# Cross-attention pipeline: key/query rotation moved to GpSimd, a third transposed key/query buffer, row-max transpose moved to another PSUM bank, and engine programs reordered

A Trainium2 kernel in raw Bass, reviewed for correctness before it was run.

## The reference

~~~python
import numpy as np
import jax
import jax.numpy as jnp
def _softmax(x, axis=-1):
    return jax.nn.softmax(x, axis=axis)
def _gelu(x):
    return jax.nn.gelu(x, approximate=True)
def _silu(x):
    return jax.nn.silu(x)
def _sigmoid(x):
    return jax.nn.sigmoid(x)
def _layernorm(x, axis=-1, eps=1e-05):
    m = jnp.mean(x, axis=axis, keepdims=True)
    v = jnp.var(x, axis=axis, keepdims=True)
    return (x - m) / jnp.sqrt(v + eps)
def _scatter_add(tgt, idx, src, axis=0):
    return tgt.at[idx].add(src)
def _segment_sum(src, seg, n):
    return jax.ops.segment_sum(src, seg, n)
kernel_name = 'mk_xattn_ffn_d1_seqx_r8_d59c8d'
def setup_inputs(seed: int=0):
    np.random.seed(seed)
    _w = jnp.asarray
    def _rec_inputs():
        import jax
        import jax.numpy as jnp
        _rk = jax.random.key(seed)
        x = 7.22e-05 + 1 * jax.random.normal(jax.random.fold_in(_rk, 1), (64, 64, 256), jnp.float32)
        _lenS = 64 - jax.random.randint(jax.random.fold_in(_rk, 7), (64,), 0, max(1, 64 // 4) + 1, jnp.int32)
        _lenS2 = 64 - jax.random.randint(jax.random.fold_in(_rk, 8), (64,), 0, max(1, 64 // 4) + 1, jnp.int32)
        _ctx_1024P = jax.random.normal(jax.random.fold_in(_rk, 11), (64, 16, 128), jnp.float32)
        _ctx_1024c = jax.random.dirichlet(jax.random.fold_in(_rk, 511), 0.3 * jnp.ones((16,), jnp.float32), (64, 64))
        _ctx_1024t = jnp.einsum('bsk,bkd->bsd', _ctx_1024c, _ctx_1024P)
        _ctx_1024t = _ctx_1024t * jax.lax.rsqrt(jnp.mean(jnp.square(_ctx_1024t)) + 1e-12) * 0.953939
        ctx_1024 = -1.39393e-06 + 0.999914 * (_ctx_1024t + 0.3 * jax.random.normal(jax.random.fold_in(_rk, 611), (64, 64, 128), jnp.float32))
        fside_BxSx2_0 = jax.random.uniform(jax.random.fold_in(_rk, 12), (64, 64, 2), jnp.float32, 0.0, 0.999707)
        return (x, ctx_1024, fside_BxSx2_0)
    x, ctx_1024, fside_BxSx2_0 = _rec_inputs()
    def _L0_xattn_setup():
        import jax, jax.numpy as jnp
        import numpy as np
        DIM = 256
        CTX_DIM = 128
        N_HEADS = 32
        HEAD_DIM = DIM // N_HEADS
        POS_DIM = 2
        B, N, CTXN = (2, 256, 256)
        ROPE_BASE = 10000.0
        def apply_axial_rope(x, pos):
            b, n, h, d = x.shape
            p = pos.shape[-1]
            dpa = d // p
            half = dpa // 2
            freqs = ROPE_BASE ** (-jnp.arange(half, dtype=x.dtype) / half)
            ang = pos[..., :, None] * freqs
            cos = jnp.cos(ang)[:, :, None, :, :]
            sin = jnp.sin(ang)[:, :, None, :, :]
            xr = x.reshape(b, n, h, p, half, 2)
            x1, x2 = (xr[..., 0], xr[..., 1])
            out = jnp.stack([x1 * cos - x2 * sin, x1 * sin + x2 * cos], axis=-1)
            return out.reshape(b, n, h, d)
        key = jax.random.key(seed)
        ks = jax.random.split(key, 8)
        x = jax.random.normal(ks[0], (B, N, DIM), jnp.float32)
        ctx = jax.random.normal(ks[1], (B, CTXN, CTX_DIM), jnp.float32)
        pos_map = jax.random.uniform(ks[2], (B, N, POS_DIM), jnp.float32)
        ctx_pos_map = jax.random.uniform(ks[3], (B, CTXN, POS_DIM), jnp.float32)
        Wq = jax.random.normal(ks[4], (DIM, DIM), jnp.float32) / np.sqrt(DIM)
        Wkv = jax.random.normal(ks[5], (CTX_DIM, 2 * DIM), jnp.float32) / np.sqrt(CTX_DIM)
        Wout = jax.random.normal(ks[6], (DIM, DIM), jnp.float32) / np.sqrt(DIM)
        bout = jnp.zeros((DIM,), jnp.float32)
        return {'x': x, 'ctx': ctx, 'pos_map': pos_map, 'ctx_pos_map': ctx_pos_map, 'Wq': Wq, 'Wkv': Wkv, 'Wout': Wout, 'bout': bout}
    _L0_xattn_all = _L0_xattn_setup()
    _L0_xattn_in = {k: v for k, v in _L0_xattn_all.items() if k in ('Wq', 'Wkv', 'Wout', 'bout')}
    del _L0_xattn_all
    def _L0_ffn_setup():
        import jax, jax.numpy as jnp
        import numpy as np
        TOP_K = 2
        key = jax.random.key(seed)
        ks = jax.random.split(key, 5)
        B, T, D, E, H = (4, 256, 256, 8, 176)
        s = 1.0 / np.sqrt(D)
        sh = 1.0 / np.sqrt(H)
        return {'x': jax.random.normal(ks[0], (B, T, D), dtype=jnp.float32), 'Wg': jax.random.normal(ks[1], (E, D), dtype=jnp.float32) * s, 'W1': jax.random.normal(ks[2], (E, H, D), dtype=jnp.float32) * s, 'W2': jax.random.normal(ks[3], (E, H, D), dtype=jnp.float32) * s, 'W3': jax.random.normal(ks[4], (E, D, H), dtype=jnp.float32) * sh}
    _L0_ffn_all = _L0_ffn_setup()
    _L0_ffn_in = {k: v for k, v in _L0_ffn_all.items() if k in ('Wg', 'W1', 'W2', 'W3')}
    del _L0_ffn_all
    return {'x': x, 'ctx_1024': ctx_1024, 'fside_BxSx2_0': fside_BxSx2_0, 'L0_xattn_Wq': _L0_xattn_in['Wq'], 'L0_xattn_Wkv': _L0_xattn_in['Wkv'], 'L0_xattn_Wout': _L0_xattn_in['Wout'], 'L0_xattn_bout': _L0_xattn_in['bout'], 'L0_ffn_Wg': _L0_ffn_in['Wg'], 'L0_ffn_W1': _L0_ffn_in['W1'], 'L0_ffn_W2': _L0_ffn_in['W2'], 'L0_ffn_W3': _L0_ffn_in['W3']}
def reference(x, ctx_1024, fside_BxSx2_0, L0_xattn_Wq, L0_xattn_Wkv, L0_xattn_Wout, L0_xattn_bout, L0_ffn_Wg, L0_ffn_W1, L0_ffn_W2, L0_ffn_W3):
    import jax
    import jax.numpy as jnp
    def _L0_xattn_ref(x, ctx, pos_map, ctx_pos_map, Wq, Wkv, Wout, bout):
        import jax, jax.numpy as jnp
        import numpy as np
        DIM = 256
        CTX_DIM = 128
        N_HEADS = 32
        HEAD_DIM = DIM // N_HEADS
        POS_DIM = 2
        B, N, CTXN = (2, 256, 256)
        ROPE_BASE = 10000.0
        def apply_axial_rope(x, pos):
            b, n, h, d = x.shape
            p = pos.shape[-1]
            dpa = d // p
            half = dpa // 2
            freqs = ROPE_BASE ** (-jnp.arange(half, dtype=x.dtype) / half)
            ang = pos[..., :, None] * freqs
            cos = jnp.cos(ang)[:, :, None, :, :]
            sin = jnp.sin(ang)[:, :, None, :, :]
            xr = x.reshape(b, n, h, p, half, 2)
            x1, x2 = (xr[..., 0], xr[..., 1])
            out = jnp.stack([x1 * cos - x2 * sin, x1 * sin + x2 * cos], axis=-1)
            return out.reshape(b, n, h, d)
        b, n, _ = x.shape
        ctx_n = ctx.shape[1]
        q = (x @ Wq).reshape(b, n, N_HEADS, HEAD_DIM)
        k, v = jnp.split(ctx @ Wkv, 2, axis=-1)
        k = k.reshape(b, ctx_n, N_HEADS, HEAD_DIM)
        v = v.reshape(b, ctx_n, N_HEADS, HEAD_DIM)
        q = apply_axial_rope(q, pos_map)
        k = apply_axial_rope(k, ctx_pos_map)
        scale = 1.0 / np.sqrt(HEAD_DIM).astype(np.float32)
        logits = jnp.einsum('bqhd,bkhd->bhqk', q, k) * scale
        w = jax.nn.softmax(logits, axis=-1)
        attn = jnp.einsum('bhqk,bkhd->bqhd', w, v)
        attn = attn.reshape(b, n, N_HEADS * HEAD_DIM)
        return attn @ Wout + bout
    def _L0_ffn_ref(x, Wg, W1, W2, W3):
        import jax, jax.numpy as jnp
        import numpy as np
        TOP_K = 2
        E = Wg.shape[0]
        scores = jnp.einsum('btd,ed->bte', x, Wg)
        topk_s, topk_i = jax.lax.top_k(scores, TOP_K)
        probs = jax.nn.softmax(topk_s, axis=-1)
        onehot = (topk_i[..., None] == jnp.arange(E)).astype(x.dtype)
        w = jnp.einsum('btk,btke->bte', probs, onehot)
        y = jnp.zeros_like(x)
        for e in range(E):
            h = jax.nn.silu(jnp.einsum('btd,hd->bth', x, W1[e])) * jnp.einsum('btd,hd->bth', x, W2[e])
            y = y + w[..., e:e + 1] * jnp.einsum('bth,dh->btd', h, W3[e])
        return y
    x = x + _L0_xattn_ref(_layernorm(x, axis=-1), ctx_1024, fside_BxSx2_0, fside_BxSx2_0, L0_xattn_Wq, L0_xattn_Wkv, L0_xattn_Wout, L0_xattn_bout)
    x = x + _L0_ffn_ref(_layernorm(x, axis=-1), L0_ffn_Wg, L0_ffn_W1, L0_ffn_W2, L0_ffn_W3)
    return x
_drawn_inputs = setup_inputs
def setup_inputs(seed=0):
    import zlib
    import numpy as np
    out = dict(_drawn_inputs(seed))
    spreads = {'L0_xattn_bout': (0.0, 0.1)}
    factors = {}
    for name, (base, spread) in spreads.items():
        noise = np.random.default_rng([zlib.crc32(name.encode()), seed]).standard_normal(out[name].shape)
        drawn = base * np.exp(spread * noise) if base else spread * noise
        out[name] = jnp.asarray(drawn.astype(out[name].dtype))
    for name, factor in factors.items():
        out[name] = (out[name] * factor).astype(out[name].dtype)
    return out
~~~

## The kernel before

This version passed the check below.

Parts that the change does not touch are left out, as marked.

~~~python
import math
from contextlib import ExitStack
import numpy as np
import concourse.bass as bass
from concourse import mybir
P = 128
ALU = mybir.AluOpType
ACT = mybir.ActivationFunctionType
F32 = mybir.dt.float32
FR = mybir.dt.float32r
BF16 = mybir.dt.bfloat16
I32 = mybir.dt.int32
U32 = mybir.dt.uint32
AX_X = mybir.AxisListType.X
MAGIC = 1.5 * 2.0 ** 23
EPS = 1e-5
class Turn:
    def __init__(self, i, c, u=2):
        self.i, self.c, self.u = i, c, u
    def plus(self, d):
        return Turn(self.i, self.c + d, self.u)
    def times(self, m, d=0):
# ... lines 23 to 40 left out
def xattn_ffn_kernel(nc, x, ctx_in, pos, Wq, Wkv, Wout, bout, Wg, W1, W2, W3, out):
    B, N, D = x.shape
    CD = ctx_in.shape[2]
    E, H, _ = W1.shape
    TOKENS = B * N
    T = TOKENS // P
    KC = D // P
    HEADS, HD = 32, 8
    RG = 4
    GH = 4
    GW = GH * HD
    TR = 4
    SCALE = float(np.float32(1.0) / np.sqrt(np.float32(HD)))
    HA = 96
    HB = H - HA
    OVER = HA - HB
    RC = TOKENS + P
    NBLK = 2 * TOKENS // P + E - 1
    SPARE = E - 1
    NPAIR = T + 6
    RW = D + 1
    NOWHERE = 1 << 20
# ... lines 63 to 67 left out
    routed = nc.dram_tensor("routed_rows", (E * RC + SPARE * P, RW), F32, kind="Internal").ap()
    results = nc.dram_tensor("result_rows", (2 * TOKENS, D), F32, kind="Internal").ap()
    with ExitStack() as es:
        def sb(name, shape, dt=F32):
            return es.enter_context(nc.sbuf_tensor(name, shape, dt))
        def sem(name):
            return es.enter_context(nc.semaphore(name))
        ps_s = es.enter_context(nc.psum_tensor("logit_banks", [P, RG * 512], F32))
        ps_qkv = es.enter_context(nc.psum_tensor("qkv_banks", [P, 1024], F32))
        ps_nd = es.enter_context(nc.psum_tensor("bank6", [P, 512], F32))
        ps_tr = es.enter_context(nc.psum_tensor("bank7", [P, 512], F32))
        banks = [ps_s[:, n * 512:(n + 1) * 512] for n in range(RG)] + [ps_qkv[:, 0:512], ps_qkv[:, 512:1024],
                                                                       ps_nd, ps_tr]
        ps_q, ps_a, ps_rank = ps_qkv[:, 0:D], ps_qkv[:, D:D + E], ps_qkv[:, D + E:D + 2 * E]
        ps_k, ps_v = ps_qkv[:, 512:768], ps_qkv[:, 768:1024]
        xres = sb("xres", [P, T, D])
        exp_i = sb("exp_i", [1, NBLK], I32)
        x_sb = sb("x_sb", [P, 2, D])
        ctx_sb = sb("ctx_sb", [P, 2, CD])
        xn = sb("xn", [P, 2, D])
        stats = sb("stats", [P, 2, 6])
        mv = sb("mv", [P, NPAIR, 2, 2])
        var_eps = sb("var_eps", [P, NPAIR, 2])
        rstd = sb("rstd", [P, NPAIR, 2])
# ... lines 92 to 94 left out
        minus_half = sb("minus_half", [P, 2])
        rope_a = sb("rope_a", [P, 512])
        negmax = sb("negmax", [P, 2, HEADS])
        mT = sb("mT", [HEADS, 2, P])
# ... lines 99 to 156 left out
        blk_exp = sb("blk_exp", [1, NBLK])
        blk_first = sb("blk_first", [1, NBLK])
        blk_row = sb("blk_row", [1, NBLK])
        cnt_i = sb("cnt_i", [1, E], I32)
        row_i = sb("row_i", [1, NBLK], I32)
        RB = 8
        xb = sb("xb", [P, RB, RW])
        act_h = sb("act_h", [P, 2, H])
        gated = sb("gated", [P, 2, H])
        blk_dest = sb("blk_dest", [P, RB], I32)
        wdiff = sb("wdiff", [P, T])
        wexp = sb("wexp", [P, T])
        wsum = sb("wsum", [P, T])
        wtop = sb("wtop", [P, 2, T])
        with ExitStack() as attention:
            def early(name, shape):
                return attention.enter_context(nc.sbuf_tensor(name, shape, F32))
            late = early("late", [P, 6144])
            mid = early("mid", [P, 4096])
            xT = early("xT", [P, TR, 3 * P])
        pT = late[:, 0:2048]
        vst = late[:, 2048:4096].rearrange("p (t v c) -> p t v c", t=2, c=32)
        qm = late[:, 4096:6144].rearrange("p (t c b h k) -> p t c b h k", t=2, c=KC, b=2, h=GH)
        km = mid[:, 0:1024].rearrange("p (c b h k) -> p c b h k", c=KC, b=2, h=GH)
        kqT = mid[:, 1024:2048].rearrange("p (t x n) -> p t x n", t=2, x=4)
        ms = mid[:, 2048:3072]
        rope_b, rot = mid[:, 3072:3584], mid[:, 3584:4096]
        w12_lo = sb("w12_lo", [P, E, KC, 2 * H], FR)
        w3_lo = sb("w3_lo", [HA, E, 2, D], FR)
        x_hi = sb("x_hi", [P, 2, D], FR)
        x_lo = sb("x_lo", [P, 2, D], FR)
        h_hi = sb("h_hi", [HA, 2, 2, P], FR)
        h_lo = sb("h_lo", [HA, 2, 2, P], FR)
        wqk_in = sem("wqk_in")
# ... lines 191 to 240 left out
        N_POOL_CONST, N_DVE_CONST, N_W = 9, 9, 2
        NWT = 2 * E * KC + E
        SLOT_BANKS = (0, 4, 4, 0, 4, 4, 0, 0, 4, 4, 0, 0)
        NWA = sum(SLOT_BANKS)
        NWB = NWT - 10
# ... lines 246 to 304 left out
        def pad_experts(eng, first, padded):
# ... lines 306 to 308 left out
            for n, reg in enumerate(counts):
                rows = eng.snap(reg, min_val=0, max_val=TOKENS)
                eng.dma_start(routed[bass.ds(rows + (first + n) * RC, P), :], pad_row[:]).then_inc(padded, 16)
        def last_weights(do_banks, stage, prepare=lambda: None):
            do_banks(range(NWA, NWA + 4))
# ... lines 314 to 318 left out
            do_banks(range(NWB + 4, NWT))
        def upto(value):
            return min(value, T) if isinstance(value, int) else value
        def upto2(value):
            return min(value, 2 * T) if isinstance(value, int) else value
        @block.sync
        def _(sp):
            def load_tile(t):
                wait_past(sp, xb_done, t.n - 1)
                wait_past(sp, xT_done, t.n - 1)
                sp.dma_start(x_sb[:, t.par, :], x_rows[bass.ds(t.times(P), P), :]).then_inc(in_tile[t.par], 16)
                sp.dma_start(ctx_sb[:, t.par, :], ctx_rows[bass.ds(t.times(P), P), :]).then_inc(in_tile[t.par], 16)
            load_tile(Turn(0, 0, TR))
            sp.dma_start(wg_raw[:], Wg).then_inc(wg_in, 16)
# ... lines 333 to 335 left out
            load_tile(Turn(0, 1, TR))
            sp.dma_start(bout_sb[:], bout.rearrange("(a n) -> a n", a=1).broadcast_to([P, D])).then_inc(w_in, 16)
            sp.dma_start(wout_sb[:, :, 0:D], Wout.rearrange("(c p) n -> p c n", p=P)).then_inc(w_in, 16)
            def load_ffn(c):
# ... lines 340 to 350 left out
            def send_max(t):
                sp.wait_ge(mT_sb, t.n + 1)
                wait_past(sp, st_done, t.times(2))
                for r in range(RG):
                    sp.dma_start(ms[32 * r:32 * r + 1, :].rearrange("a (g n) -> a g n", n=P),
                                 mT[8 * r:8 * r + 8, t.par, :]).then_inc(ms_in, 16)
            def body(do, t):
                do(send_max, t.plus(1))
# ... lines 359 to 398 left out
        def _(pool):
            nc.gpsimd.memset(minus_half[:], -0.5).then_inc(pool_const, 1)
            nc.gpsimd.memset(ident[:], 0.0).then_inc(pool_step, 1)
            nc.gpsimd.memset(mask32[:], 1.0).then_inc(pool_step, 1)
            nc.gpsimd.memset(tri[:], 1.0).then_inc(pool_step, 1)
            nc.gpsimd.memset(pad_row[:], 0.0).then_inc(pool_step, 1)
            pool.wait_ge(pool_step, 4)
            nc.gpsimd.affine_select(out=ident[:], in_=ident[:], compare_op=ALU.not_equal, fill=1.0, base=0,
                                    pattern=[[-1, P]], channel_multiplier=1).then_inc(pool_const, 1)
            nc.gpsimd.affine_select(out=mask32[:], in_=mask32[:], compare_op=ALU.is_ge, fill=0.0, base=0,
                                    pattern=[[-4, 32]], channel_multiplier=1).then_inc(pool_step, 1)
            pool.wait_ge(pool_step, 5)
            nc.gpsimd.affine_select(out=mask32[:], in_=mask32[:], compare_op=ALU.is_ge, fill=0.0, base=3,
                                    pattern=[[4, 32]], channel_multiplier=-1).then_inc(pool_const, 1)
            nc.gpsimd.affine_select(out=tri[:], in_=tri[:], compare_op=ALU.is_gt, fill=0.0, base=0,
                                    pattern=[[1, P]], channel_multiplier=-1).then_inc(pool_const, 1)
            nc.gpsimd.iota(dest_i[:], [[P, T], [TOKENS, 2]], base=0, channel_multiplier=1).then_inc(pool_const, 1)
            nc.gpsimd.iota(iota_ei[:], [[1, E]], base=0, channel_multiplier=0).then_inc(pool_const, 1)
            nc.gpsimd.iota(jrow_i[:], [[1, NBLK]], base=0, channel_multiplier=0).then_inc(pool_const, 1)
            nc.gpsimd.memset(pad_row[:, D:RW], float(NOWHERE)).then_inc(pool_const, 1)
            nc.gpsimd.memset(onesrow[:], 1.0).then_inc(pool_const, 1)
            def pair(t):
                j = t.c + 4
                kinds = slice(0 if t.plus(4).within(T) else 1, 2 if t.plus(-2).within(T) else 1)
                if kinds.start == 0:
                    pool.wait_ge(mv1_done, t.n + 5)
                if kinds.stop == 2:
                    pool.wait_ge(mv2_done, t.n - 1)
                nc.gpsimd.tensor_scalar(var_eps[:, j, kinds], mv[:, j, kinds, 1], EPS, None, ALU.add)\
                    .then_inc(eps_done, 1)
                nc.gpsimd.tensor_scalar(negmean[:, j, kinds], mv[:, j, kinds, 0], -1.0, None, ALU.mult)\
                    .then_inc(negmean_done, 1)
                pool.wait_ge(eps_done, j + 1)
                nc.gpsimd.tensor_tensor(rstd[:, j, kinds], var_eps[:, j, kinds], minus_half[:, kinds], ALU.pow)\
                    .then_inc(rstd_done, 1)
                pool.wait_ge(rstd_done, j + 1)
                if kinds.start == 0:
                    nc.gpsimd.tensor_tensor(std1[:, j:j + 1], var_eps[:, j, 0:1], rstd[:, j, 0:1], ALU.mult)\
                        .then_inc(std_done, 1)
                if kinds.stop == 2:
                    pool.wait_ge(negmean_done, j + 1)
                    nc.gpsimd.tensor_tensor(bias[:, j, 1:2], negmean[:, j, 1:2], rstd[:, j, 1:2], ALU.mult)\
                        .then_inc(bias_done, 1)
            def normalise_x(t):
                pool.wait_ge(negmean_done, t.n + 1)
                wait_past(pool, xT_done, t.n - 1)
                nc.gpsimd.tensor_scalar(xn[:, t.par, :], x_sb[:, t.par, :], negmean[:, t.n, 0:1],
                                        rstd[:, t.n, 0:1], ALU.add, ALU.mult).then_inc(xn_done, 1)
            def add_bias(t):
                pool.wait_ge(w_in, 16 * N_W)
                nc.gpsimd.tensor_tensor(xres[:, bass.ds(t.n, 1), :].rearrange("p a d -> p (a d)"),
                                        x_sb[:, t.par, :], bout_sb[:], ALU.add).then_inc(xb_done, 1)
            def mask_keys(t):
                pool.wait_ge(kqT_sb, t.n + 1)
                wait_past(pool, s_done, t.n)
                for c in range(KC):
                    nc.gpsimd.tensor_tensor(
                        km[:, c], kqT[:, t.par, KC + c].rearrange("p (b k) -> p b k", b=2).unsqueeze(2).broadcast_to(
                            [P, 2, GH, N]),
                        mask[:].unsqueeze(1).unsqueeze(3).broadcast_to([P, 2, GH, N]), ALU.mult).then_inc(km_done, 1)
            def scatter(t):
                pool.wait_ge(slot_done, t.n + 1)
                pool.wait_ge(x2c_done, t.n + 1)
                for k in range(2):
                    nc.gpsimd.indirect_dma_start(
                        routed[:, :], bass.IndirectOffsetOnAxis(ap=slots[:, t.slot(TR), k:k + 1], axis=0),
                        xs[:, t.slot(TR), k, :], None).then_inc(scattered[t.slot(TR)], 16)
            pool.wait_ge(dve_const, N_DVE_CONST)
            def body(do, t):
                if t.plus(4).within(T) or t.plus(-2).within(T):
                    pair(t)
                do(normalise_x, t.plus(4))
                do(add_bias, t.plus(4))
                do(mask_keys, t.plus(2))
                do(scatter, t.plus(-3))
            pipeline(body)
            def take_dest(b):
                pool.wait_ge(blk_in[b.slot(RB)], b.round(RB) * 16 + 16)
                wait_past(pool, y_out[b.slot(RB)], b.round(RB) * 16)
                apart(pool)
                nc.gpsimd.tensor_copy(blk_dest[:, b.slot(RB):b.slot(RB) + 1], xb[:, b.slot(RB), D:RW])\
                    .then_inc(dest_done, 1)
            def store_block(b):
                pool.wait_ge(y_copied, b.n + 1)
                pool.wait_ge(dest_done, b.n + 1)
                apart(pool)
                nc.gpsimd.indirect_dma_start(
                    results[:, :], bass.IndirectOffsetOnAxis(ap=blk_dest[:, b.slot(RB):b.slot(RB) + 1], axis=0),
                    y_sb[:, b.slot(RB), :], None, bounds_check=2 * TOKENS - 1, oob_is_err=False)\
                    .then_inc(y_out[b.slot(RB)], 16)
            pool.wait_ge(wt_sb, E * KC + E)
            for w3 in (w3_hi, w3_lo):
                nc.gpsimd.memset(w3[0:OVER, :, 1, :].bitcast(F32), 0.0).then_inc(w3_zero, 1)
            def ffn_body(do, b):
                do(take_dest, b)
# ... lines 494 to 496 left out
        def _(dve):
            V = nc.vector
# ... lines 499 to 505 left out
            def rope(t):
# ... lines 507 to 509 left out
                wait_past(dve, v_sb, t.n - 1)
                wait_past(dve, rot_done, t.n)
                cos = cos_t[:, t.n, :]
                qk = ps_qkv[:].rearrange("p (x f) -> p x f", x=2)[:, :, 0:D]
# ... lines 514 to 516 left out
                for i in range(2):
                    sn = sin_t[:, t.n, i, :]
                    o = rope_b.rearrange("p (x s i h c) -> p x s i h c", x=2, s=2 * RG, i=2, c=4)[:, :, :, i]
                    q = qk.rearrange("p x (s i h c) -> p x s i h c", s=2 * RG, i=2, c=4)[:, :, :, 1 - i]
                    for x in range(2):
                        ins = V.tensor_tensor(
                            o[:, x], q[:, x],
                            sn.unsqueeze(1).unsqueeze(1).broadcast_to([P, 2 * RG, GH, 4]), ALU.mult)
                ins.then_inc(rope_done, 1)
            def keep_gate(t):
                dve.wait_ge(std_done, t.n + 1)
                dve.wait_ge(gate_w_sb, 2)
                V.scalar_tensor_tensor(gate_x[:, t.slot(TR + 1), :], ps_a, std1[:, t.n:t.n + 1], gate_b[:],
                                       ALU.mult, ALU.add).then_inc(gate_x_done, 1)
            def rotate(t):
                dve.wait_ge(rope_done, t.n + 1)
                wait_past(dve, kqT_done, t.n)
                V.tensor_tensor(rot[:], rope_a[:], rope_b[:], ALU.add).then_inc(rot_done, 1)
            def peak(t):
                dve.wait_ge(s_done, t.n + 1)
                for half in range(2):
                    V.tensor_reduce(negmax[:, t.par, 16 * half:16 * half + 16],
                                    ps_s[:, 1024 * half:1024 * half + 1024].rearrange("p (h k) -> p h k", k=N),
                                    AX_X, ALU.max, negate=True).then_inc(max_done, 1)
            def invert_sums(t):
                dve.wait_ge(pv_done, t.times(2, 2))
                wait_past(dve, norm_done, t.n)
                V.reciprocal(rden[:], ps_nd[:, D:2 * D]).then_inc(rden_done, 1)
# ... lines 545 to 550 left out
            def residual(t):
                dve.wait_ge(out_done, t.n + 1)
                dve.wait_ge(xb_done, t.n + 1)
                V.tensor_tensor(row(t), ps_nd[:, 0:D], row(t), ALU.add).then_inc(x1_done, 1)
            def scores(t):
                dve.wait_ge(gate_x_done, t.n + 1)
# ... lines 557 to 569 left out
            def best_experts(t):
                dve.wait_ge(route_step, t.times(4, 1))
                V.max_index(idx8[:], top8[:, t.n, :], gate_s[:]).then_inc(route_step, 1)
            def mark_choices(t):
                dve.wait_ge(route_step, t.times(4, 2))
                V.tensor_tensor(onehot[:], iota_e[:].unsqueeze(1).broadcast_to([P, 2, E]),
                                idx8[:, 0:2].unsqueeze(2).broadcast_to([P, 2, E]), ALU.is_equal).then_inc(route_step, 1)
            def join_choices(t):
                dve.wait_ge(route_step, t.times(4, 3))
                wait_past(dve, rank_done, t.n)
                V.tensor_tensor(chosen[:], onehot[:, 0, :], onehot[:, 1, :], ALU.add).then_inc(top_done, 1)
            def place_tokens(t):
                dve.wait_ge(rank_done, t.n + 1)
                wait_past(dve, chosen_done, t.n)
                V.tensor_tensor(place[:], ps_rank, region[:], ALU.add).then_inc(rank_read, 1)
                V.tensor_tensor(seen[:], seen[:], chosen[:], ALU.add).then_inc(chosen_done, 1)
            def select_places(t):
                dve.wait_ge(rank_read, t.n + 1)
                V.tensor_tensor(place2[:], onehot[:], place[:].unsqueeze(1).broadcast_to([P, 2, E]), ALU.mult)\
                    .then_inc(route_step, 1)
            def set_slots(t):
                dve.wait_ge(route_step, t.times(4, 4))
                wait_past(dve, scattered[t.slot(TR)], t.round(TR) * 32)
                with nc.allow_low_precision(reason="sums of one row number and zeros"):
                    V.tensor_reduce(slots[:, t.slot(TR), :], place2[:], AX_X, ALU.add).then_inc(slot_done, 1)
            steps = [0]
            def step(ins):
# ... lines 597 to 615 left out
            def prepare():
                dve.wait_ge(wg_in, 16)
                step(V.tensor_reduce(wg_sum[:], wg_raw[:], AX_X, ALU.add))
                step(V.tensor_scalar(wg_mean[:], wg_sum[:], -1.0 / D, None, ALU.mult))
                V.tensor_scalar(wg_c[:], wg_raw[:], wg_mean[:, 0:1], None, ALU.add).then_inc(wg_centred, 1)
                dve.wait_ge(wqk_in, 32)
                def by_head(into, raw):
# ... lines 623 to 654 left out
                    V.tensor_tensor(lo, ps, hi.bitcast(F32), ALU.subtract).then_inc(wt_sb, 1)
            def body(do, t):
                do(residual, t.plus(-2))
                do(scores, t.plus(-2))
                do(stats_of_x1, t.plus(-2))
                do(rope, t.plus(2))
                do(mean_of_x1, t.plus(-2))
                do(keep_gate, t.plus(2))
                do(peak, t.plus(1))
                do(rotate, t.plus(2))
                do(best_scores, t.plus(-2))
                do(best_experts, t.plus(-2))
                do(mark_choices, t.plus(-2))
                do(join_choices, t.plus(-2))
                weights(t, 0)
                do(invert_sums, t.plus(-1))
                do(normalise_attn, t.plus(-1))
                do(place_tokens, t.plus(-2))
                do(select_places, t.plus(-2))
# ... lines 674 to 715 left out
            def split_xbT(b):
                dve.wait_ge(bT_hi, b.n + 1)
                V.tensor_tensor(x_lo[:, b.par, :], ps_tr[:, 0:D], x_hi[:, b.par, :].bitcast(F32), ALU.subtract).then_inc(bT_sb, 1)
            def copy_y(b):
                dve.wait_ge(y_done, b.n + 1)
# ... lines 721 to 728 left out
            dve.wait_ge(wexp_done, 1)
            V.tensor_scalar(wsum[:], wexp[:], 1.0, None, ALU.add).then_inc(wtop_done, 1)
            dve.wait_ge(wtop_done, 1)
            V.reciprocal(wtop[:, 0, :], wsum[:]).then_inc(wtop_done, 1)
# ... lines 733 to 735 left out
            def combine(i, u):
                dve.wait_ge(y_back[u], i * 32 + 32)
                wait_past(dve, o_done, i * 8 + 2 * u)
                for a in range(2):
                    t = i * 8 + (2 * u + a)
                    V.scalar_tensor_tensor(y_half[:, a], y_in[:, u, 0, a], wtop[:, 0, bass.ds(t, 1)],
                                           xres[:, bass.ds(t, 1), :].rearrange("p a d -> p (a d)"),
                                           ALU.mult, ALU.add).then_inc(half_done, 1)
                wait_past(dve, o_stored[u], i * 16)
                for a in range(2):
                    t = i * 8 + (2 * u + a)
                    dve.wait_ge(half_done, t + 1)
                    V.scalar_tensor_tensor(o_sb[:, u, a], y_in[:, u, 1, a], wtop[:, 1, bass.ds(t, 1)], y_half[:, a],
                                           ALU.mult, ALU.add).then_inc(o_done, 1)
            for u in range(4):
                combine(0, u)
# ... lines 752 to 755 left out
        def _(act):
            S = nc.scalar
            def copy_xT(t):
                act.wait_ge(xT_done, t.n + 1)
                wait_past(act, v_done, t.n - TR + 1)
                S.activation(xT[:, t.slot(TR)], ps_tr[:, 0:3 * P], ACT.Copy).then_inc(xT_sb, 1)
            def copy_v(t):
                act.wait_ge(v_done, t.n + 1)
                wait_past(act, pv_done, t.times(2, -2))
                for c in range(2):
                    into = vst[64 * c:64 * c + 64, t.par].rearrange("p (j q) c -> p j q c", q=2)
                    for q in range(2):
                        ins = S.activation(into[:, :, q, 16 * c + 8 * q:16 * c + 8 * q + 8],
                                           ps_v[64 * c:64 * c + 64, :].rearrange(
                                               "p (j q d) -> p j q d", q=2, d=HD)[:, :, q], ACT.Copy)
                ins.then_inc(v_sb, 1)
            def copy_kqT(t):
                act.wait_ge(kqT_done, t.n + 1)
                wait_past(act, st_done, t.times(2, -3))
                S.activation(kqT[:, t.par].rearrange("p x n -> p (x n)"), ps_tr[:], ACT.Copy).then_inc(kqT_sb, 1)
            def mask_queries(t):
                act.wait_ge(kqT_sb, t.n + 1)
                wait_past(act, st_done, t.times(2, -3))
                for h in range(GH):
                    ins = S.activation(qm[:, t.par, :, :, h, :],
                                       kqT[:, t.par, 0:KC].rearrange("p c (b k) -> p c b k", b=2), ACT.Copy,
                                       scale=mask[:, h:h + 1])
                ins.then_inc(qm_done, 1)
            def copy_mT(t):
                act.wait_ge(mT_done, t.n + 1)
                wait_past(act, ms_in, t.times(16 * RG, -16 * RG))
                S.activation(mT[:, t.par, :], ps_tr[0:HEADS, 0:P], ACT.Copy).then_inc(mT_sb, 1)
            def exponential(t, half):
                act.wait_ge(st_done, t.times(2, half + 1))
                wait_past(act, pv_done, t.times(2, half - 1))
                S.activation(pT[:, 1024 * half:1024 * half + 1024], ps_s[:, 1024 * half:1024 * half + 1024], ACT.Exp,
                             scale=SCALE).then_inc(exp_done, 1)
            def normalise_x1(t):
                act.wait_ge(bias_done, t.n + 1)
                wait_past(act, scattered[t.slot(TR)], t.round(TR) * 32)
                row = xres[:, bass.ds(t.n, 1), :].rearrange("p a d -> p (a d)")
# ... lines 797 to 799 left out
                S.activation(xs[:, t.slot(TR), :, D:RW],
                             dest[:, bass.ds(t.n, 1), :].rearrange("p a k -> p (a k)").unsqueeze(2), ACT.Copy)\
                    .then_inc(x2c_done, 1)
            def weights(t, slot):
                copy_weights(banks_of(t, slot))
            def copy_weights(which):
                for n in which:
                    act.wait_ge(wt_done, n + 1)
                    hi, _, ps = weight_copy(n)
                    S.activation(hi, ps, ACT.Copy).then_inc(wt_hi, 1)
            def sines():
                act.wait_ge(rope_tables, 1)
# ... lines 812 to 819 left out
            def copy_gate_weights():
                act.wait_ge(wout_T, 1)
                S.activation(woutT, ps_nd[:], ACT.Copy).then_inc(wout_T_sb, 1)
                act.wait_ge(bout_T, 1)
                S.activation(boutT, ps_nd[:, 0:D], ACT.Copy).then_inc(bout_T_sb, 1)
                act.wait_ge(gate_w, 1)
                S.activation(wout_sb[:, :, D:D + E], ps_nd[:, D:D + 2 * E].rearrange("p (c e) -> p c e", c=KC), ACT.Copy)\
                    .then_inc(gate_w_sb, 1)
                S.activation(gate_b[:], ps_nd[:, D + 2 * E:D + 3 * E], ACT.Copy).then_inc(gate_w_sb, 1)
            act.wait_ge(dve_const, N_DVE_CONST)
            def body(do, t):
                if is_first(t, 4):
                    copy_wg()
                if is_first(t, 3):
                    copy_gate_weights()
                do(mask_queries, t.plus(1))
                do(copy_mT, t.plus(1))
                do(normalise_x1, t.plus(-2))
                weights(t, 0)
                do(exponential, t, 0)
                do(copy_kqT, t.plus(2))
                do(copy_v, t.plus(1))
                do(exponential, t, 1)
                weights(t, 1)
                do(copy_xT, t.plus(4))
                if is_first(t, 4):
                    sines()
                weights(t, 2)
                weights(t, 3)
            pipeline(body)
            pad_experts(act, E // 2, pad2_in)
            def copy_xbT(b):
                act.wait_ge(bT_done, b.n + 1)
                wait_past(act, h_done, b.n - 1)
                S.activation(x_hi[:, b.par, :], ps_tr[:, 0:D], ACT.Copy).then_inc(bT_hi, 1)
            def copy_hT(b):
                act.wait_ge(hT_done, b.n + 1)
# ... lines 857 to 879 left out
        def _(pe):
            M = nc.tensor
            def transpose_x(t):
                pe.wait_ge(xn_done, t.n + 1)
                pe.wait_ge(in_tile[t.par], t.half * 32 + 32)
                wait_past(pe, xT_sb, t.n)
                wait_past(pe, kqT_sb, t.n - 1)
                for c in range(KC):
                    M.transpose(ps_tr[:, c * P:(c + 1) * P], xn[:, t.par, c * P:(c + 1) * P], ident[:])
                M.transpose(ps_tr[:, D:D + P], ctx_sb[:, t.par, :], ident[:]).then_inc(xT_done, 1)
            def project_k(t):
                pe.wait_ge(xT_sb, t.n + 1)
                wait_past(pe, rope_done, t.n)
                wait_past(pe, v_sb, t.n - 2)
                M.matmul(ps_k, xT[:, t.slot(TR), D:D + P], wk_p[:], start=True, stop=True)
            def project_q(t):
                pe.wait_ge(xT_sb, t.n + 1)
                wait_past(pe, rope_done, t.n)
                wait_past(pe, gate_x_done, t.n)
                wait_past(pe, rank_read, t.n - 4)
                for c in range(KC):
                    ins = M.matmul(ps_qkv[:, 0:D + E], xT[:, t.slot(TR), c * P:(c + 1) * P], wq_p[:, c, :],
                                   start=(c == 0), stop=(c == KC - 1))
                ins.then_inc(qk_done, 1)
            def project_v(t):
                pe.wait_ge(xT_sb, t.n + 1)
                wait_past(pe, v_sb, t.n)
                pe.wait_ge(rope_done, upto(t.n + 2))
                for b in range(2):
                    for c in range(2):
                        ins = M.matmul(ps_v[64 * c:64 * c + 64, b * P:(b + 1) * P],
                                       xT[:, t.slot(TR), D + 64 * b:D + 64 * b + 64], wv_p[:, c, :],
                                       start=True, stop=True)
                ins.then_inc(v_done, 1)
            def transpose_kq(t):
                pe.wait_ge(rot_done, t.n + 1)
                pe.wait_ge(xT_sb, upto(t.n + 2))
                wait_past(pe, mT_sb, t.n)
                for x in range(4):
                    ins = M.transpose(ps_tr[:, x * P:(x + 1) * P], rot[:, x * P:(x + 1) * P], ident[:])
                ins.then_inc(kqT_done, 1)
            def logits(t):
                pe.wait_ge(km_done, t.times(KC, KC))
                wait_past(pe, exp_done, t.times(2, -2))
                for b in range(2):
                    for c in range(KC):
                        for r in range(RG):
                            rows = slice(32 * r, 32 * r + 32)
                            ins = M.matmul(banks[r][64 * c:64 * c + 64, b * D:(b + 1) * D],
                                           kqT[rows, t.par, c, 64 * b:64 * b + 64],
                                           km[rows, c, b].rearrange("p h k -> p (h k)"), start=True, stop=True)
                ins.then_inc(s_done, 1)
            def transpose_max(t):
                pe.wait_ge(max_done, t.times(2, 2))
                pe.wait_ge(xT_sb, upto(t.n + 3))
                pe.wait_ge(kqT_sb, t.n + 1)
                M.transpose(ps_tr[0:HEADS, 0:P], negmax[:, t.par, :], ident[:]).then_inc(mT_done, 1)
            def shifted_logits(t):
                pe.wait_ge(qm_done, t.n + 1)
                pe.wait_ge(max_done, upto2(t.times(2, 4)))
                for b in range(2):
                    for c in range(KC):
                        for r in range(RG):
                            rows = slice(32 * r, 32 * r + 32)
                            M.matmul(banks[r][64 * c:64 * c + 64, b * D:(b + 1) * D],
                                     kqT[rows, t.par, KC + c, 64 * b:64 * b + 64],
                                     qm[rows, t.par, c, b].rearrange("p h k -> p (h k)"),
                                     start=(b == 0), stop=False, skip_group_check=True)
                pe.wait_ge(ms_in, t.times(16 * RG, 16 * RG))
                for r in range(RG):
                    row = slice(32 * r, 32 * r + 1)
                    for c in range(KC):
                        ins = M.matmul(banks[r][64 * c:64 * c + 64, :], ones_row[row, :],
                                       ms[row, :].rearrange("p (g c k) -> p g c k", c=KC, k=N)[:, :, c, :],
                                       start=False, stop=True, skip_group_check=True)
                    if r % 2:
                        ins.then_inc(st_done, 1)
            def attend(t, c):
                pe.wait_ge(exp_done, t.times(2, c + 1))
                if c == 0:
                    pe.wait_ge(v_sb, t.n + 1)
# ... lines 961 to 977 left out
            def project_out(t):
                pe.wait_ge(norm_done, t.n + 1)
                for c in range(KC):
                    ins = M.matmul(ps_nd[:, 0:D + E], attnT[:, c * P:(c + 1) * P], wout_sb[:, c, :],
                                   start=(c == 0), stop=(c == KC - 1))
                ins.then_inc(out_done, 1)
            def rank(t):
                pe.wait_ge(top_done, t.n + 1)
                wait_past(pe, chosen_done, t.n)
                pe.wait_ge(rope_done, upto(t.n + 5))
                pe.wait_ge(gate_x_done, upto(t.n + 5))
                M.matmul(ps_rank, tri[:], chosen[:], start=True, stop=False)
                M.matmul(ps_rank, ones_bf[:], seen[:], start=False, stop=True).then_inc(rank_done, 1)
            def weights(t, slot):
                transpose_weights(banks_of(t, slot))
            def transpose_weights(which):
                for n in which:
                    kind, e, c = weight_bank(n)
                    if n == 0:
# ... lines 997 to 1042 left out
            def body(do, t):
                if is_first(t, 4):
                    transpose_wg()
                if is_first(t, 3):
                    pe.wait_ge(wqk_ready, KC + 2)
                do(logits, t.plus(1))
                do(attend, t.plus(-1), 0)
                do(attend, t.plus(-1), 1)
                weights(t, 0)
                do(transpose_max, t.plus(1))
                do(shifted_logits, t)
                do(rank, t.plus(-2))
                weights(t, 1)
                do(transpose_kq, t.plus(2))
                do(project_k, t.plus(3))
                do(project_v, t.plus(1))
                do(project_out, t.plus(-1))
                do(project_q, t.plus(3))
                if is_first(t, 3):
                    make_gate_weights()
                weights(t, 2)
                do(transpose_x, t.plus(4))
                weights(t, 3)
# ... lines 1066 to 1123 left out
_INS = ['x', 'ctx_1024', 'fside_BxSx2_0', 'L0_xattn_Wq', 'L0_xattn_Wkv', 'L0_xattn_Wout', 'L0_xattn_bout',
        'L0_ffn_Wg', 'L0_ffn_W1', 'L0_ffn_W2', 'L0_ffn_W3']
def kernel(**inputs):
# ... lines 1127 to 1132 left out
    for name in _INS:
        a = _np.ascontiguousarray(inputs[name])
        arrays[f"in_{name}_dram"] = a
        args.append(nc.dram_tensor(f"in_{name}_dram", a.shape, _mybir.dt.from_np(a.dtype), kind="ExternalInput").ap())
    args.append(nc.dram_tensor("out_0_dram", (64, 64, 256), _mybir.dt.float32, kind="ExternalOutput").ap())
# ... lines 1138 to 1141 left out
~~~

## The change

The change shortens the critical loop of the attention pipeline. The final rotary addition moves from VectorE to GpSimd. The row-max transpose leaves the shared transpose bank for free columns of the query bank, so it no longer takes turns in that bank with the key/query and input transposes. A three-deep ring for the transposed keys and queries lets `transpose_kq` and `copy_kqT` run early in each trip, and both exponentials then run back to back.

~~~diff
--- before.py
+++ after.py
@@ -78,8 +78,9 @@
         ps_tr = es.enter_context(nc.psum_tensor("bank7", [P, 512], F32))
         banks = [ps_s[:, n * 512:(n + 1) * 512] for n in range(RG)] + [ps_qkv[:, 0:512], ps_qkv[:, 512:1024],
                                                                        ps_nd, ps_tr]
         ps_q, ps_a, ps_rank = ps_qkv[:, 0:D], ps_qkv[:, D:D + E], ps_qkv[:, D + E:D + 2 * E]
+        ps_mT = ps_qkv[0:HEADS, D + 2 * E:D + 2 * E + P]
         ps_k, ps_v = ps_qkv[:, 512:768], ps_qkv[:, 768:1024]
         xres = sb("xres", [P, T, D])
         exp_i = sb("exp_i", [1, NBLK], I32)
         x_sb = sb("x_sb", [P, 2, D])
@@ -162,8 +163,9 @@
         RB = 8
         xb = sb("xb", [P, RB, RW])
         act_h = sb("act_h", [P, 2, H])
         gated = sb("gated", [P, 2, H])
+        kqT_third = sb("kqT_third", [P, 512])
         blk_dest = sb("blk_dest", [P, RB], I32)
         wdiff = sb("wdiff", [P, T])
         wexp = sb("wexp", [P, T])
         wsum = sb("wsum", [P, T])
@@ -177,9 +179,11 @@
         pT = late[:, 0:2048]
         vst = late[:, 2048:4096].rearrange("p (t v c) -> p t v c", t=2, c=32)
         qm = late[:, 4096:6144].rearrange("p (t c b h k) -> p t c b h k", t=2, c=KC, b=2, h=GH)
         km = mid[:, 0:1024].rearrange("p (c b h k) -> p c b h k", c=KC, b=2, h=GH)
-        kqT = mid[:, 1024:2048].rearrange("p (t x n) -> p t x n", t=2, x=4)
+        kqT_ring = [mid[:, 1024:1536], mid[:, 1536:2048], kqT_third[:]]
+        def kqT(t):
+            return kqT_ring[t.slot(3)].rearrange("p (x n) -> p x n", x=4)
         ms = mid[:, 2048:3072]
         rope_b, rot = mid[:, 3072:3584], mid[:, 3584:4096]
         w12_lo = sb("w12_lo", [P, E, KC, 2 * H], FR)
         w3_lo = sb("w3_lo", [HA, E, 2, D], FR)
@@ -452,9 +456,9 @@
                 pool.wait_ge(kqT_sb, t.n + 1)
                 wait_past(pool, s_done, t.n)
                 for c in range(KC):
                     nc.gpsimd.tensor_tensor(
-                        km[:, c], kqT[:, t.par, KC + c].rearrange("p (b k) -> p b k", b=2).unsqueeze(2).broadcast_to(
+                        km[:, c], kqT(t)[:, KC + c].rearrange("p (b k) -> p b k", b=2).unsqueeze(2).broadcast_to(
                             [P, 2, GH, N]),
                         mask[:].unsqueeze(1).unsqueeze(3).broadcast_to([P, 2, GH, N]), ALU.mult).then_inc(km_done, 1)
             def scatter(t):
                 pool.wait_ge(slot_done, t.n + 1)
@@ -462,16 +466,21 @@
                 for k in range(2):
                     nc.gpsimd.indirect_dma_start(
                         routed[:, :], bass.IndirectOffsetOnAxis(ap=slots[:, t.slot(TR), k:k + 1], axis=0),
                         xs[:, t.slot(TR), k, :], None).then_inc(scattered[t.slot(TR)], 16)
+            def rotate(t):
+                pool.wait_ge(rope_done, t.n + 1)
+                wait_past(pool, kqT_done, t.n)
+                nc.gpsimd.tensor_tensor(rot[:], rope_a[:], rope_b[:], ALU.add).then_inc(rot_done, 1)
             pool.wait_ge(dve_const, N_DVE_CONST)
             def body(do, t):
+                do(rotate, t.plus(2))
                 if t.plus(4).within(T) or t.plus(-2).within(T):
                     pair(t)
                 do(normalise_x, t.plus(4))
-                do(add_bias, t.plus(4))
                 do(mask_keys, t.plus(2))
                 do(scatter, t.plus(-3))
+                do(add_bias, t.plus(4))
             pipeline(body)
             def take_dest(b):
                 pool.wait_ge(blk_in[b.slot(RB)], b.round(RB) * 16 + 16)
                 wait_past(pool, y_out[b.slot(RB)], b.round(RB) * 16)
@@ -527,12 +536,8 @@
                 dve.wait_ge(std_done, t.n + 1)
                 dve.wait_ge(gate_w_sb, 2)
                 V.scalar_tensor_tensor(gate_x[:, t.slot(TR + 1), :], ps_a, std1[:, t.n:t.n + 1], gate_b[:],
                                        ALU.mult, ALU.add).then_inc(gate_x_done, 1)
-            def rotate(t):
-                dve.wait_ge(rope_done, t.n + 1)
-                wait_past(dve, kqT_done, t.n)
-                V.tensor_tensor(rot[:], rope_a[:], rope_b[:], ALU.add).then_inc(rot_done, 1)
             def peak(t):
                 dve.wait_ge(s_done, t.n + 1)
                 for half in range(2):
                     V.tensor_reduce(negmax[:, t.par, 16 * half:16 * half + 16],
@@ -660,9 +665,8 @@
                 do(rope, t.plus(2))
                 do(mean_of_x1, t.plus(-2))
                 do(keep_gate, t.plus(2))
                 do(peak, t.plus(1))
-                do(rotate, t.plus(2))
                 do(best_scores, t.plus(-2))
                 do(best_experts, t.plus(-2))
                 do(mark_choices, t.plus(-2))
                 do(join_choices, t.plus(-2))
@@ -770,22 +774,22 @@
                                                "p (j q d) -> p j q d", q=2, d=HD)[:, :, q], ACT.Copy)
                 ins.then_inc(v_sb, 1)
             def copy_kqT(t):
                 act.wait_ge(kqT_done, t.n + 1)
-                wait_past(act, st_done, t.times(2, -3))
-                S.activation(kqT[:, t.par].rearrange("p x n -> p (x n)"), ps_tr[:], ACT.Copy).then_inc(kqT_sb, 1)
+                wait_past(act, st_done, t.times(2, -4))
+                S.activation(kqT_ring[t.slot(3)], ps_tr[:], ACT.Copy).then_inc(kqT_sb, 1)
             def mask_queries(t):
                 act.wait_ge(kqT_sb, t.n + 1)
                 wait_past(act, st_done, t.times(2, -3))
                 for h in range(GH):
                     ins = S.activation(qm[:, t.par, :, :, h, :],
-                                       kqT[:, t.par, 0:KC].rearrange("p c (b k) -> p c b k", b=2), ACT.Copy,
+                                       kqT(t)[:, 0:KC].rearrange("p c (b k) -> p c b k", b=2), ACT.Copy,
                                        scale=mask[:, h:h + 1])
                 ins.then_inc(qm_done, 1)
             def copy_mT(t):
                 act.wait_ge(mT_done, t.n + 1)
                 wait_past(act, ms_in, t.times(16 * RG, -16 * RG))
-                S.activation(mT[:, t.par, :], ps_tr[0:HEADS, 0:P], ACT.Copy).then_inc(mT_sb, 1)
+                S.activation(mT[:, t.par, :], ps_mT, ACT.Copy).then_inc(mT_sb, 1)
             def exponential(t, half):
                 act.wait_ge(st_done, t.times(2, half + 1))
                 wait_past(act, pv_done, t.times(2, half - 1))
                 S.activation(pT[:, 1024 * half:1024 * half + 1024], ps_s[:, 1024 * half:1024 * half + 1024], ACT.Exp,
@@ -832,15 +836,15 @@
                     copy_wg()
                 if is_first(t, 3):
                     copy_gate_weights()
                 do(mask_queries, t.plus(1))
+                do(copy_kqT, t.plus(2))
                 do(copy_mT, t.plus(1))
                 do(normalise_x1, t.plus(-2))
                 weights(t, 0)
                 do(exponential, t, 0)
-                do(copy_kqT, t.plus(2))
+                do(exponential, t, 1)
                 do(copy_v, t.plus(1))
-                do(exponential, t, 1)
                 weights(t, 1)
                 do(copy_xT, t.plus(4))
                 if is_first(t, 4):
                     sines()
@@ -896,8 +900,9 @@
                 pe.wait_ge(xT_sb, t.n + 1)
                 wait_past(pe, rope_done, t.n)
                 wait_past(pe, gate_x_done, t.n)
                 wait_past(pe, rank_read, t.n - 4)
+                wait_past(pe, mT_sb, t.n - 1)
                 for c in range(KC):
                     ins = M.matmul(ps_qkv[:, 0:D + E], xT[:, t.slot(TR), c * P:(c + 1) * P], wq_p[:, c, :],
                                    start=(c == 0), stop=(c == KC - 1))
                 ins.then_inc(qk_done, 1)
@@ -913,9 +918,8 @@
                 ins.then_inc(v_done, 1)
             def transpose_kq(t):
                 pe.wait_ge(rot_done, t.n + 1)
                 pe.wait_ge(xT_sb, upto(t.n + 2))
-                wait_past(pe, mT_sb, t.n)
                 for x in range(4):
                     ins = M.transpose(ps_tr[:, x * P:(x + 1) * P], rot[:, x * P:(x + 1) * P], ident[:])
                 ins.then_inc(kqT_done, 1)
             def logits(t):
@@ -925,25 +929,24 @@
                     for c in range(KC):
                         for r in range(RG):
                             rows = slice(32 * r, 32 * r + 32)
                             ins = M.matmul(banks[r][64 * c:64 * c + 64, b * D:(b + 1) * D],
-                                           kqT[rows, t.par, c, 64 * b:64 * b + 64],
+                                           kqT(t)[rows, c, 64 * b:64 * b + 64],
                                            km[rows, c, b].rearrange("p h k -> p (h k)"), start=True, stop=True)
                 ins.then_inc(s_done, 1)
             def transpose_max(t):
                 pe.wait_ge(max_done, t.times(2, 2))
-                pe.wait_ge(xT_sb, upto(t.n + 3))
-                pe.wait_ge(kqT_sb, t.n + 1)
-                M.transpose(ps_tr[0:HEADS, 0:P], negmax[:, t.par, :], ident[:]).then_inc(mT_done, 1)
+                wait_past(pe, mT_sb, t.n)
+                M.transpose(ps_mT, negmax[:, t.par, :], ident[:]).then_inc(mT_done, 1)
             def shifted_logits(t):
                 pe.wait_ge(qm_done, t.n + 1)
                 pe.wait_ge(max_done, upto2(t.times(2, 4)))
                 for b in range(2):
                     for c in range(KC):
                         for r in range(RG):
                             rows = slice(32 * r, 32 * r + 32)
                             M.matmul(banks[r][64 * c:64 * c + 64, b * D:(b + 1) * D],
-                                     kqT[rows, t.par, KC + c, 64 * b:64 * b + 64],
+                                     kqT(t)[rows, KC + c, 64 * b:64 * b + 64],
                                      qm[rows, t.par, c, b].rearrange("p h k -> p (h k)"),
                                      start=(b == 0), stop=False, skip_group_check=True)
                 pe.wait_ge(ms_in, t.times(16 * RG, 16 * RG))
                 for r in range(RG):
@@ -983,8 +986,9 @@
                 ins.then_inc(out_done, 1)
             def rank(t):
                 pe.wait_ge(top_done, t.n + 1)
                 wait_past(pe, chosen_done, t.n)
+                pe.wait_ge(mT_sb, upto(t.n + 4))
                 pe.wait_ge(rope_done, upto(t.n + 5))
                 pe.wait_ge(gate_x_done, upto(t.n + 5))
                 M.matmul(ps_rank, tri[:], chosen[:], start=True, stop=False)
                 M.matmul(ps_rank, ones_bf[:], seen[:], start=False, stop=True).then_inc(rank_done, 1)
@@ -1048,13 +1052,13 @@
                 do(logits, t.plus(1))
                 do(attend, t.plus(-1), 0)
                 do(attend, t.plus(-1), 1)
                 weights(t, 0)
+                do(transpose_kq, t.plus(2))
                 do(transpose_max, t.plus(1))
                 do(shifted_logits, t)
                 do(rank, t.plus(-2))
                 weights(t, 1)
-                do(transpose_kq, t.plus(2))
                 do(project_k, t.plus(3))
                 do(project_v, t.plus(1))
                 do(project_out, t.plus(-1))
                 do(project_q, t.plus(3))
~~~

## The check

The check is the build for the chip, then a run in the instruction-level simulator with its race detector on. The run must end, and the outputs must be finite and agree with the reference within bounds. The ways it can end:

A. it passes
B. a data race: two accesses to the same memory (SBUF, PSUM or DRAM) that nothing orders, a PSUM bank conflict among them
C. a semaphore race: a wait that different increments can meet, or an increment or clear that is not ordered with a wait and can change what the wait sees
D. deadlock or hang: instructions wait on each other for ever, whether the build finds the cycle, the simulator stops, or the run times out
E. NaN or inf turns up in an output or on the way
F. wrong values: finite, but they differ from the reference by more than the check allows
G. a read of memory that was never written or still holds another tile's data, or an access out of bounds
H. the build refuses the kernel: no space, an operand or instruction that the hardware rules do not allow, or a check of the builder such as low-precision accumulation
I. the chip stops the program with an error

## The review, before the run

Notation: τ is the trip. The pipeline is unrolled in Python: `j = t.c + 4` indexes `mv` directly. `slot(TR + 1)` is already used, so `slot(3)` should be a plain remainder too.

**Bank 4 (least trusted).** It now holds `ps_q`, `ps_a`, `ps_rank` and `ps_mT` (columns 272 to 399, inside the 512). PE writes it; VectorE and ScalarE read it. The Trainium skill's PSUM page says two engines on one bank and quadrant collide even when both only read, so every pair needs an order.
- `transpose_max(τ+1)` waits `max_done` for `peak(τ+1)`. On VectorE that follows `rope(τ+2)`, `keep_gate(τ+2)` and the previous trip's `place_tokens(τ-3)`. The new `wait_past(pe, mT_sb, t.n)` covers `copy_mT(τ)`.
- `rank(τ-2)` waits `mT_sb` ≥ `upto(t.n + 4)` = τ+2, so `copy_mT(τ+1)` is over. `place_tokens(τ-2)` follows through `rank_done`.
- `project_q(τ+3)` waits `mT_sb` ≥ τ+2, which also covers early trips without a rank. `rope(τ+3)` needs its result.
- `mT_sb` reaches T = 32. `rank` is clamped and `project_q` asks for at most 30.
- Accumulation: the two matmuls of `project_q` are adjacent, and so are the two of `rank`. The transpose clears written-bits while no group is open, and every later read follows a fresh write of its own columns.

**Bank 7.**
- `transpose_kq(τ+2)` waits `xT_sb` ≥ τ+4, so `copy_xT(τ+3)` is over.
- `transpose_x(τ+4)` waits `kqT_sb` ≥ τ+3, so `copy_kqT(τ+2)` is over.
- At the end no `transpose_x` separates `transpose_kq(30)` from `transpose_kq(31)`. The order still holds: `logits(30)` precedes it on PE and waits `km_done`, and `mask_keys(30)` waited `kqT_sb` ≥ 31.
- `copy_mT` no longer reads this bank, so dropping its waits is sound.

**kqT ring.** `copy_kqT(t)` overwrites tile t-3. It waits `st_done` ≥ 2t-4, which is both halves of `shifted_logits(t-3)`. That follows `logits(t-3)`, `mask_keys(t-3)` and `mask_queries(t-3)` through `km_done` and `qm_done`. Live tiles in trip τ are τ, τ+1 and τ+2: three distinct slots. All shown users are converted.

**Rotation.**
- GpSimd `rotate(t)` waits `rope_done` ≥ t+1 before reading `rope_a` and `rope_b`, and `kqT_done` ≥ t before overwriting `rot`.
- `rope(t)` keeps `wait_past(dve, rot_done, t.n)`, now a cross-engine guard against overwriting its inputs early.
- All operands are SBUF and fp32, which GpSimd can reach. `rot_done` still has one incrementer.
- `rope_b` and `rot` share space with `w3_lo` and `x_hi`. PE waited `rot_done` ≥ 32 long before the tail, and the tail's writers follow PE.

**Deadlock, trip τ.**
- `rope(τ+2)` needs only trip τ-1 work: `project_q(τ+2)`, `copy_v(τ)`, `rotate(τ+1)`. The chain then runs `rotate(τ+2)`, `transpose_kq(τ+2)`, `copy_kqT(τ+2)`, `copy_mT(τ+1)`, `rank(τ-2)`, `place_tokens(τ-2)`.
- `copy_mT` also needs `peak(τ+1)`, which needs `logits(τ+1)` and so `mask_keys(τ+1)` from trip τ-1. No edge returns.
- `rotate` stands ahead of `pair(τ)` on GpSimd, so a late `mv1_done` cannot block it.
- `add_bias(τ+4)` now follows `mask_keys(τ+2)` and `scatter(τ-3)`. It gates a reload of `x_sb` that this trip's rotation does not need.
- `copy_v(τ+1)` after both exponentials is fine: PE issues `shifted_logits(τ)` before `project_v(τ+1)`.
- ScalarE `weights(t, 0)` now follows `copy_kqT`, but PE transposes that slot before `transpose_kq`, so nothing loops.

**Remaining doubt.** `kqT_third` adds 2 KiB per partition, and the full SBUF total is not visible. Hidden lines for the early and late weight banks could rely on an order that moved. The visible chains through `pair`, `km_done` and `rot_done` survive.

**Numerics.** It is the same fp32 addition on another engine, and the maxima are only copied through other columns.

Chances: A 86%, B 5%, C 1%, D 3%, E 0.5%, F 1%, G 0.5%, H 3%, I 0%.

Forecast: A

## The result

The version passed the check. It also gave the right result on a Trainium2 chip.

## Why

The version passed the check and gave the right result on a Trainium2 chip. No earlier try and no run with a part left out is shown, so what follows is read from the code. Every "would have" below was not run. Trips are counted as τ, so `t.plus(3)` in trip τ is tile τ+3, and T is 4096 / 128 = 32.

**Bank 4 was the riskiest place.** `ps_mT` puts the row maxima in columns 272 to 399, beside the queries, gates and ranks. The columns are disjoint, but the Trainium skill's PSUM page says that two engines on one bank and quadrant collide even when both read. Each pair of engines therefore needs an order.
- Before `transpose_max(τ+1)`, PE waits `max_done` from `peak(τ+1)`. On VectorE that follows `rope(τ+2)`, `keep_gate(τ+2)` and the previous trip's `place_tokens`. `wait_past(pe, mT_sb, t.n)` covers the copy of tile τ.
- Before `rank(τ-2)`, `pe.wait_ge(mT_sb, upto(t.n + 4))` asks for τ+2 increments, so `copy_mT(τ+1)` is over. Without this line, nothing shown between `transpose_max` and `rank` on PE waits for that copy. PE's rank write, and then VectorE's read in `place_tokens`, could have met ScalarE's read.
- Before `project_q(τ+3)`, `wait_past(pe, mT_sb, t.n - 1)` asks for τ+2 too. Where a rank runs, the rank has already waited. The line matters in trips -1, 0 and 1, where maxima are copied but `rank(τ-2)` does not yet exist.

Each count is also the largest that works. One more in either wait would ask for `copy_mT(τ+2)`. Its transpose stands on PE in trip τ+1, after both waiters in code order. PE would then have waited for its own later instruction.

**Bank 7.** `transpose_kq(τ+2)` waits for `copy_xT(τ+3)`, and `transpose_x(τ+4)` waits `kqT_sb` ≥ τ+3. Those two waits alternate the bank's users. In trip 29 no `transpose_x` of trip 28 separates `transpose_kq(30)` from `transpose_kq(31)`. There `logits(30)`, earlier on PE, waits `km_done`, and `mask_keys(30)` had waited for `kqT_sb` to reach 31.

**The ring.** `copy_kqT(t)` waits `st_done` ≥ 2t-4. `shifted_logits` adds two per tile, so that count means tiles 0 to t-3 are finished, and tile t-3 is the one in the reused slot. GpSimd's and ScalarE's reads of that tile lie behind the same count, because PE waited `km_done` and `qm_done`. With the new number and only two slots, the copy would have overwritten tile t-2 while `shifted_logits(t-2)` could still be reading it.

**The rotation.** In the old version one engine wrote `rope_a` and `rope_b` and added them. Now VectorE writes and GpSimd adds, so `wait_past(dve, rot_done, t.n)` in `rope` now states a cross-engine order. The same order also runs through PE: `transpose_kq(τ+2)` waits `rot_done` before PE reaches `project_q(τ+3)`, whose result `rope(τ+3)` reads (its wait for that result is in a left-out line). Keeping the direct wait means the guard does not hang on PE's order. `rot` itself is held by `wait_past(pool, kqT_done, t.n)`.

**Queue orders.** GpSimd issues `rotate` first in the trip. It needs only this trip's `rope` and the previous trip's `transpose_kq`. ScalarE's `copy_kqT` then needs `transpose_kq(τ+2)`, which PE issues before `transpose_max` and `shifted_logits`. No visible wait leads back.

**Not settled.** The orders in left-out lines, such as the weight banks and the tail that reuses this memory, are confirmed only by the pass. The runs do not show which waits are strictly needed, nor whether the new order is faster.

## On a chip

A simulator pass covers the simulator's model and the orders its race detector sees; shared SBUF ports under real timing are left to the chip. Here the chip result was right, so that gap did not show, though a right result does not by itself prove every order. This rests on the reported chip result and on the skill's PSUM and SBUF pages, which describe bank collisions and the port pair that VectorE and GpSimd share.

## The review in hindsight

The forecast was right. The step that decided it was treating the shared bank as the hazard rather than the disjoint columns: "every pair needs an order". The review then counted `mT_sb` to τ+2 for both `rank` and `project_q`, and saw that the second wait "also covers early trips without a rank".

It also closed a gap in bank 7 that the steady state hides, the end of the pipeline where no `transpose_x` lies between two `transpose_kq` calls. It found the order through `logits` and `mask_keys`.

On the ring it matched 2t-4 against two increments per tile, and it noticed that `rot_done` had become a cross-engine guard. The left-out lines were marked as a doubt. No real flaw stands out.

## What to carry to other kernels

When a value moves to free columns of a PSUM bank already in use, list every engine that touches any column of that bank in the same quadrant and find an order for each pair, reads against reads included. Check the first and last trips separately, because a stage that orders the steady state may not run there. When a ring is deepened, recount its reuse wait against the increments per tile. When work moves to another engine, keep the waits that order it against the work left behind.
